# A change to a kernel

A Trainium2 kernel in raw Bass. Each change is traced through the code before it is run; then its result is given, and at the end why.

## The inputs

From the reference program:

~~~python
kernel_name = 'mk_gnn_ffn_d1_gnn_r8_1e4717'
~~~

The reference program's inputs, by name, type and shape:

~~~text
x: float32 [1250, 1024]
src: int32 [40000]
dst: int32 [40000]
L0_gnn_W_self0: float32 [1024, 1024]
L0_gnn_W_neigh0: float32 [1024, 1024]
L0_gnn_b0: float32 [1024]
L0_gnn_W_self1: float32 [1024, 1024]
L0_gnn_W_neigh1: float32 [1024, 1024]
L0_gnn_b1: float32 [1024]
L0_ffn_W1: float32 [4096, 1024]
L0_ffn_b1: float32 [4096]
L0_ffn_W2: float32 [1024, 4096]
L0_ffn_b2: float32 [1024]
~~~

## The kernel

This version passes the check below. Parts that the changes do not touch are left out, as marked.

~~~python
from contextlib import ExitStack
import concourse.bass as bass
from concourse import mybir
F32, F32R, BF16, FP16 = mybir.dt.float32, mybir.dt.float32r, mybir.dt.bfloat16, mybir.dt.float16
I32, I8, FP8 = mybir.dt.int32, mybir.dt.int8, mybir.dt.float8e4
ALU = mybir.AluOpType
ACT = mybir.ActivationFunctionType
AX = mybir.AxisListType.X
P = 128
N, D, H, E = 1250, 1024, 4096, 40000
NT = -(-N // P)
NPAD = NT * P
LAST = N - (NT - 1) * P
KD = D // P
KH = H // P
CH = 418
NW = 3 * CH
TAILC = NW - (NT - 1) * P
HALF = D // 2
QE = 4
GE = QE * P
NGRP = -(-E // GE)
FULLG = E // GE
WD = 50
NWIN = N // WD
WC = NT * WD
# ... lines 27 to 31 left out
WT = 4 * D * D // (P * D)
ds = bass.ds
def pairs(eng, count, body, first=1, last=0):
    for i in range(2 * first):
        body(i, i % 2)
    middle = (count - 2 * first - 2 * last) // 2
    if middle > 0:
        with eng.Fori(first, first + middle) as j:
            for u in range(2):
                body(2 * j + u, u)
    for i in range(2 * (first + max(middle, 0)), count):
        body(i, i % 2)
def gnn_ffn(nc, x, src, dst, Ws0, Wn0, b0, Ws1, Wn1, b1, W1, fb1, W2, fb2, out):
    with ExitStack() as ctx:
        base = -(-nc.sbuf_base // 32) * 32
        def at(name, shape, dt, offset):
            return nc.alloc_sbuf_tensor_at(name, shape, dt, offset=base + offset, align_bytes=4)
        def sem(name):
            return ctx.enter_context(nc.semaphore(name))
# ... lines 51 to 57 left out
        BLK = KD * NW * 4
        AT = at("AT", [P, NT, NW], F32R, 0)
# ... lines 60 to 86 left out
        dinvB = at("dinvB", [P, NW], F32, R2 + 20480 + 4 * NW)
        hx = at("hx", [P, 2, D], F32, R2 + 20480)
        hTs = [at("hTs_hi", [P, NW], F32R, R2 + 20480), at("hTs_lo", [P, NW], F32R, R2 + 20480 + 4 * NW)]
        R3 = max(R2 + 20480 + 8 * NW, q)
        wst = at("wst", [P, 2, D], F32, R3)
        wgt = at("wgt", [P, D], BF16, R3 + 8192)
        w8 = at("w8", [P, 2, D], FP8, R3 + 10240)
        junk = at("junk", [P, D], F32, R3 + 8192)
# ... lines 95 to 126 stand in the diff
            CO += -(-size // 8) * 8
            return t
        iota_l = const("iota_l", [P, P], BF16, 2 * P)
        iota_m = const("iota_m", [P, NT, WD], FP16, 2 * WC)
        lo = const("lo", [P, NGRP, QE], BF16, 2 * NGRP * QE)
        ident = const("ident", [P, P], F32, 512)
# ... lines 133 to 138 left out
        gval = const("gval", [P, 1], F32, 4)
        ext = const("ext", [P, 2], F32, 8)
        rel = const("rel", [P, 2, NWIN], F32, 8 * NWIN)
        rmax = const("rmax", [P, 1], F32, 8)
        bnd = const("bnd", [P, 3, NWIN], F32, 12 * NWIN)
        VP = 16
# ... lines 145 to 151 stand in the diff
        s2 = const("s2", [P, NT], F32, 40)
        lnv = const("lnv", [P, 6, NT], F32, 240)
        deg = const("deg", [P, NT], F32, 40)
        dinv = const("dinv", [P, NT], F32, 40)
        wabs = const("wabs", [P, 2 * WT], F32, 8 * WT)
        wsum = const("wsum", [P, 2], F32, 8)
# ... lines 158 to 164 left out
        gmax = const("gmax", [P, 8], F32, 32)
        l3 = const("l3", [P, 2, 4], F32, 32)
        assert CO >= R3 + 12288 and base + CO <= nc.sbuf_usable_end, (base + CO, nc.sbuf_usable_end)
        PS = ctx.enter_context(nc.psum_tensor("PS", [P, 8, 512], F32))
        S = {}
# ... lines 170 to 172 left out
        new("consts_ready", "idx_loaded", "x_loaded", "idx_float", "ecols_turned", "ecols_ready", "group_ranges",
            "ranges_turned", "tile_max", "tile_max_turned", "table_ready", "dve_small", "onehot_ready",
            "onehot_free", "counts_done", "atx_ready", "at_evicted", "keys_base", "keys_ready",
# ... lines 176 to 182 stand in the diff
            "nb_scaled", "ev_ready", "xb_ready", "x1_ready", "ln_stats", "ln_std", "ln_small", "hn2_ready",
            "qa_int", "qa_ready", "xq_turned", "w1p_loaded", "w2p_loaded", "fb1_loaded", "fb2_loaded",
            "xqr_ready", "xb2_ready", "f1_done", "pre_ready", "gel_ready", "amax_done", "gscale_ready",
            "q8b_ready", "qb_ready", "f2_done", "fo_ready", "wq_ready", "wq_mask", "pads_stored")
# ... lines 187 to 191 left out
        def met(eng):
            name = "met_sp" if eng is nc.sync else "met_dve" if eng is nc.vector else "met_pe"
            eng.sem_inc(S[name], 1)
# ... lines 195 to 199 left out
        hT_v = hT_d.rearrange("h (k p) n -> p h k n", p=P)
# ... lines 201 to 203 left out
        def _(sp):
# ... lines 205 to 222 left out
            def load_w0(m, part):
# ... lines 224 to 227 left out
                W = (Wn0, Ws0)[part].rearrange("(k p) n -> p k n", p=P)
                sp.dma_start(w0st[:], W[:, :, ds(m * P, P)]).then_inc(S["w0_loaded"], 16)
            def load_hst(f, u):
                if not (isinstance(f, int) and f == 0):
                    sp.wait_ge(S["hh_ready"], f)
                    sp.wait_ge(S["hl_ready"], f)
                sp.dma_start(hst[:], hn_t[:, :, ds(f * P, P)]).then_inc(S["hst_loaded"], 16)
                if isinstance(f, int) and f < 2:
                    load_w0(0, f)
                if isinstance(f, int) and f == 0:
                    sp.wait_ge(S["heavy_ready"], 1)
# ... lines 239 to 245 left out
            pairs(sp, KD, load_hst)
            sp.wait_ge(S["mT_hi_ready"], KD)
            sp.wait_ge(S["mT_lo_ready"], KD)
            def load_hx(t, u):
                if not (isinstance(t, int) and t < 2):
# ... lines 251 to 259 stand in the diff
                sp.wait_ge(S["hTs_lo_ready"], m + 1)
# ... lines 261 to 283 stand in the diff
                            sp.wait_ge(S["P_done"], NT * j + NT + n)
                        elif early:
                            sp.wait_ge(S["O_done"], NT * (j - 1) + NT + n)
                        elif is_o:
                            sp.wait_ge(S["O_done"], NT * j + n)
                        else:
                            sp.wait_ge(S["P_done"], NT * j + n)
                    for p in range(2):
                        sp.dma_start(hTr[:, u, p].bitcast(F32), hT_v[:, p, :, ds(t * P, P)]).then_inc(S[f"hTr_loaded{u}"], 16)
# ... lines 293 to 298 left out
                    if j or not early:
                        sp.wait_ge(S["x1_ready"], NT * j + t - 1)
                    rows = LAST if isinstance(t, int) and t == NT - 1 else P
                    sp.dma_start(xr[0:rows, u, :], x[ds(t * P, rows), HALF * j:HALF * j + HALF])\
                      .then_inc(S[f"xr_loaded{u}"], 16)
                    if j:
                        if not early:
                            sp.wait_ge(S[f"x1b_stored{u}"], 8 * (t - u))
# ... lines 307 to 312 left out
                def turn_xq(t):
                    sp.wait_ge(S["qa_ready"], t + 1)
                    met(sp)
                    sp.dma_start_transpose(xqT[:, :, ds(t * P, P)], qa[:].rearrange("p k c -> p (k c)"))\
                      .then_inc(S["xq_turned"], 16)
                def rest(t, u):
                    if isinstance(t, int) and t == 1:
                        load_tile(0, 0)
                        load_tile(1, 1)
                        if ph < 3:
                            load_w1(ph + 1, 0)
# ... lines 324 to 355 stand in the diff
                sp.dma_start(fx[:, u, :], x1_d[ds(t * P, P), :]).then_inc(S[f"fx_loaded{u}"], 16)
            def turn_q(t, u):
                sp.wait_ge(S["qb_ready"], 4 * t + 4)
# ... lines 359 to 362 left out
                sp.dma_start_transpose(qT[:, u], qb[:].rearrange("p k c -> p (k c)")).then_inc(S[f"qT_turned{u}"], 16)
            def store_out(t, u):
                rows = LAST if isinstance(t, int) and t == NT - 1 else P
                sp.wait_ge(S["fo_ready"], t + 1)
                sp.dma_start(out[ds(t * P, rows), :], fo[0:rows, u, :]).then_inc(S[f"out_stored{u}"], 16)
# ... lines 368 to 382 left out
        def _(g):
            small = [0]
            def chain(ins):
                small[0] += 1
                ins.then_inc(S["pool_small"], 1)
                g.wait_ge(S["pool_small"], small[0])
# ... lines 389 to 464 left out
            def o_step(j):
                def step(t, u):
                    early = isinstance(t, int) and t < 2
                    c = slice(HALF * j, HALF * j + HALF)
                    if j == 0 and not early:
                        g.wait_ge(S[f"x1a_stored{u}"], 8 * (t - u))
                    if j == 0:
                        g.wait_ge(S[f"xr_loaded{u}"], 8 * (t - u) + 16)
                    else:
                        g.wait_ge(S[f"xr_loaded{u}"], 8 * (t - u) + 96)
                    if early and t == 0 and j == 0:
                        g.wait_ge(S["b1_loaded"], 16)
                    g.tensor_tensor(xr[:, u, :], xr[:, u, :], b1bc[:, c], ALU.add).then_inc(S["xb_ready"], 1)
                    g.wait_ge(S["xb_ready"], NT * j + t + 1)
                    g.wait_ge(S["ev_ready"], NT * j + t + 1)
                    if j and not early:
                        g.wait_ge(S["hn2_ready"], t - 1)
                        g.wait_ge(S[f"x1b_stored{u}"], 8 * (t - u))
                    g.tensor_tensor(x1t[:, u, c], xr[:, u, :], ev[:, u, :], ALU.add).then_inc(S["x1_ready"], 1)
                    g.wait_ge(S["x1_ready"], NT * j + t + 1)
                    g.dma_start(x1_v[ds(t, 1), :, c].rearrange("a p d -> p (a d)"), x1t[:, u, c])\
                     .then_inc(S[f"x1{'ab'[j]}_stored{u}"], 16)
                    if j == 0:
                        wstep(t + 50, u, 1, 2)
                return step
            pairs(g, NT, o_step(0))
            for n in range(60, 64):
# ... lines 492 to 507 stand in the diff
        @block.scalar
        def _(act):
            act.wait_ge(S["consts_ready"], 2)
            act.activation(AT[:, :, N:NW], zeros[:, 0:NT * (NW - N)].rearrange("p (s c) -> p s c", s=NT), ACT.Copy)\
               .then_inc(S["at_evicted"], 1)
            def keys(w, u):
                act.activation(keyw[:, u], key0[:], ACT.Identity, bias=wneg0[:, ds(w, 1)]).then_inc(S["keys_ready"], 1)
# ... lines 515 to 522 left out
            act.activation(lnv[:, 0, :], s1[:], ACT.Copy, scale=-1.0 / D).then_inc(S["mean_ready"], 1)
# ... lines 524 to 542 left out
            def window(w, u, aw=0):
# ... lines 544 to 549 left out
                bank = PS[:, u, 0:WC].rearrange("p (s c) -> p s c", s=NT)
# ... lines 551 to 595 left out
            act.wait_ge(S["agg_done"], KD)
            for t in range(NT):
                n = TAILC if t == NT - 1 else P
                for b in range(2):
                    act.wait_ge(S["hn_turned"], 2 * t + b + 1)
# ... lines 601 to 612 stand in the diff
                act.wait_ge(S["d0_relu"], m + 1)
                if first:
                    act.wait_ge(S["hn_turned"], 2 * NT)
                else:
                    act.wait_ge(S["hT_stored"], 32 * m)
# ... lines 618 to 629 stand in the diff
                    if j:
                        act.wait_ge(S["O_done"], NT)
                    act.activation(Pm[0][:, ds(t, 1), :], PS[:, u, :], ACT.Copy).then_inc(S["P_hi_ready"], 1)
                if j == 0:
                    hi_w1(1)
# ... lines 635 to 637 left out
                def o_step(t, u):
                    act.wait_ge(S["O_done"], NT * j + t + 1)
                    if j or not (isinstance(t, int) and t < 2):
                        act.wait_ge(S["x1_ready"], NT * j + t - 1)
                    act.activation(ev[:, u, :], PS[:, 4 + u, :], ACT.Identity, scale=dinv[:, ds(t, 1)])\
                       .then_inc(S["nb_scaled"], 1)
                    if j and not (isinstance(t, int) and t == 0):
                        ln2(t - 1)
                def ln2(t):
# ... lines 647 to 650 left out
                    act.activation(q8a[:], hn2[:], ACT.Identity, scale=l2[:, 12:13]).then_inc(S["qa_int"], 1)
                pairs(act, NT, o_step)
                if j == 0:
                    hi_w1(3)
                else:
                    ln2(NT - 1)
            def quant(t, u, c):
                act.wait_ge(S["gscale_ready"], t + 1)
# ... lines 659 to 672 stand in the diff
            pairs(act, NT, ffn)
        @block.vector
        def _(v):
            small = [0]
            def chain(ins):
                small[0] += 1
                ins.then_inc(S["dve_small"], 1)
                v.wait_ge(S["dve_small"], small[0])
# ... lines 681 to 694 left out
            for w in range(2):
                ins = v.tensor_scalar(ranges[:, w * NWIN:(w + 1) * NWIN], rel[:, 0], gidx[:, w:w + 1], None, ALU.mult)
# ... lines 697 to 729 left out
            def onehots(t, u):
                first = v.value_load(tab[0:1, 0, ds(t, 1)], min_val=0, max_val=NGRP - 1)
                end = v.value_load(tab[0:1, 1, ds(t, 1)], min_val=1, max_val=NGRP)
                off = v.value_load(tab[0:1, 2, ds(t, 1)], min_val=2 * P - NGRP, max_val=2 * P + NWIN * NGRP)
                v.wait_ge(S["keys_ready"], t + 1)
                met(v)
                with v.Fori(first, end) as grp:
                    slot = v.snap((grp + off) % RING)
                    v.wait_ge(S["onehot_free"], grp + off + 1)
                    for h in range(QE):
                        ins = v.tensor_scalar(oh_m[:, ds(slot, 1), h, :], iota_m[:].rearrange("p s d -> p (s d)"),
                                              keyw[:, u, h, ds(grp, 1)], None, ALU.is_equal)
                    ins.then_inc(S["onehot_ready"], 1)
# ... lines 743 to 749 left out
            pairs(v, NWIN, onehots, first=1, last=1)
            v.wait_ge(S["hn_stored"], 16)
# ... lines 752 to 766 stand in the diff
                 .then_inc(S["wsum_ready"], 1)
            def weight_scales():
                v.wait_ge(S["wsum_spread"], 1)
                chain(v.tensor_scalar(wsc[:], PS[:, 6, 0:2], 1.0 / (H * D), EPS, ALU.mult, ALU.max))
# ... lines 771 to 774 left out
            def ternary(n, u, w):
                v.wait_ge(S[f"wst_loaded{u}"], 8 * (n - u) + 16)
                if not (isinstance(n, int) and n == 0):
                    v.wait_ge(S["wq_ready"], n)
                v.tensor_scalar(wgt[:], wst[:, u, :], wthr[:, w:w + 1], None, ALU.is_gt).then_inc(S["wq_mask"], 1)
                v.wait_ge(S["wq_mask"], n + 1)
                if not (isinstance(n, int) and n < 2):
                    v.wait_ge(S[f"w8_stored{u}"], 8 * (n - u))
                met(v)
                v.scalar_tensor_tensor(out=w8[:, u, :], in0=wst[:, u, :], scalar=wthr[:, 2 + w:3 + w], in1=wgt[:],
                                       op0=ALU.is_lt, op1=ALU.subtract, saturate=False).then_inc(S["wq_ready"], 1)
            def lo_hst(f, u):
                v.wait_ge(S["hh_ready"], f + 1)
                v.tensor_tensor(hl[:, u], hst[:], hh[:, u].bitcast(F32), ALU.subtract).then_inc(S["hl_ready"], 1)
# ... lines 789 to 796 left out
            def agg(f, u):
# ... lines 798 to 801 left out
                if not (isinstance(f, int) and f == 0):
                    v.wait_ge(S["mT_lo_ready"], f)
                v.wait_ge(S["agg_done"], f + 1)
                v.tensor_tensor(aggs[:].rearrange("p (c n) -> p c n", c=3), PS[:, 3 * u:3 * u + 3, 0:CH],
                                dinvB[:].rearrange("p (c n) -> p c n", c=3), ALU.mult).then_inc(S["aggs_ready"], 1)
                v.wait_ge(S["mT_hi_ready"], f + 1)
                v.tensor_tensor(mT[1][:, ds(f, 1), :], aggs[:].unsqueeze(1), mT[0][:, ds(f, 1), :].bitcast(F32),
                                ALU.subtract).then_inc(S["mT_lo_ready"], 1)
# ... lines 810 to 812 left out
            for t in range(NT):
                n = TAILC if t == NT - 1 else P
                for b in range(2):
                    v.wait_ge(S["hnT_hi_ready"], 2 * t + b + 1)
                    cols = slice(t * P, t * P + n)
                    v.tensor_tensor(hnT[1][:, 4 * b:4 * b + 4, cols],
# ... lines 819 to 824 stand in the diff
                    lo_w0(m + 1, 0)
                for i in range(5):
                    n = 5 * m + i
# ... lines 828 to 844 stand in the diff
                    step[0] += 1
                    ins.then_inc(S["ln_small"], 1)
                    v.wait_ge(S["ln_small"], LS * t + step[0])
                v.wait_ge(S[f"x1a_loaded{u}"], 8 * (t - u) + 16)
                v.wait_ge(S["x1_ready"], NT + t + 1)
# ... lines 850 to 867 left out
                chained(v.reciprocal(l2[:, 11:12], l2[:, 10:11]))
                chained(v.tensor_scalar(xsc[:, ds(t, 1)], l2[:, 10:11], wneg[:, 0:1], None, ALU.mult))
                chained(v.tensor_scalar(l2[:, 12:13], l2[:, 11:12], QB, None, ALU.mult))
                v.wait_ge(S["qa_int"], t + 1)
                if not (isinstance(t, int) and t == 0):
# ... lines 873 to 879 stand in the diff
                    v.tensor_tensor(Pm[1][:, ds(t, 1), :], PS[:, ds(u, 1), :], Pm[0][:, ds(t, 1), :].bitcast(F32),
# ... lines 881 to 892 stand in the diff
                    v.wait_ge(S["nb_scaled"], NT * j + t + 1)
                    v.tensor_tensor(ev[:, u, :], PS[:, 2 + u, :], ev[:, u, :], ALU.add).then_inc(S["ev_ready"], 1)
                    if j == 0:
                        ternary(t + 50, u, 1)
                    elif not (isinstance(t, int) and t == 0):
                        ln2(t - 1, 1 - u)
# ... lines 899 to 905 left out
            def add_out(t, u):
# ... lines 907 to 910 left out
                v.scalar_tensor_tensor(out=fo[:, u, :].rearrange("p (a n) -> p a n", a=2),
                                       in0=PS[:, 4 + 2 * u:6 + 2 * u, :], scalar=l3[:, u, 3:4],
                                       in1=fx[:, u, :].rearrange("p (a n) -> p a n", a=2),
                                       op0=ALU.mult, op1=ALU.add).then_inc(S["fo_ready"], 1)
# ... lines 915 to 922 stand in the diff
                    if c > 1 or not (isinstance(t, int) and t == 0):
                        v.wait_ge(S["gel_ready"], 8 * t + c - 1)
                    v.scalar_tensor_tensor(out=pre[:, c % 2, :], in0=PS[:, c % 4, :], scalar=xsc[:, ds(t, 1)],
                                           in1=fb1bc[:, cs], op0=ALU.mult, op1=ALU.add).then_inc(S["pre_ready"], 1)
# ... lines 927 to 931 left out
                def chained(ins):
                    step[0] += 1
                    ins.then_inc(S["dve_small"], 1)
# ... lines 935 to 939 left out
                v.tensor_scalar(l3[:, u, 1:2], l3[:, u, 0:1], QB, None, ALU.mult).then_inc(S["gscale_ready"], 1)
                for c in range(4):
# ... lines 942 to 945 left out
                    v.tensor_copy(qb[:, 8 * c:8 * c + 8, :].rearrange("p (c r) i -> p c r i", r=2),
                                  q8b[:, D * c:D * c + D].rearrange("p (c i r) -> p c r i", r=2, i=P))\
                     .then_inc(S["qb_ready"], 1)
                if not (isinstance(t, int) and t == 0):
# ... lines 950 to 956 stand in the diff
        @block.tensor
        def _(pe):
            pe.wait_ge(S["consts_ready"], 2)
            pe.wait_ge(S["idx_float"], 2)
            for w in range(2):
                for h in range(QE):
                    ins = pe.transpose(PS[:, 6 + w, h * P:(h + 1) * P], rawf[:, w, h * P:(h + 1) * P], ident[:])
                ins.then_inc(S["ecols_turned"], 1)
            pe.wait_ge(S["group_ranges"], 1)
            pe.transpose(PS[:, 0, 0:P], ranges[:], ident[:]).then_inc(S["ranges_turned"], 1)
            pe.wait_ge(S["tile_max"], 1)
            pe.transpose(PS[:, 1, 0:P], spread[:], ident[:]).then_inc(S["tile_max_turned"], 1)
            pe.wait_ge(S["table_ready"], 1)
            pe.sem_inc(S["onehot_ready"], 2 * P)
            pe.wait_ge(S["low_ready"], 1)
            def counts(t, u):
                first = pe.value_load(tab[0:1, 0, ds(t, 1)], min_val=0, max_val=NGRP - 1)
                end = pe.value_load(tab[0:1, 1, ds(t, 1)], min_val=1, max_val=NGRP)
                off = pe.value_load(tab[0:1, 2, ds(t, 1)], min_val=2 * P - NGRP, max_val=2 * P + NWIN * NGRP)
# ... lines 976 to 978 left out
                with pe.Fori(first, end) as grp:
                    slot = pe.snap((grp + off) % RING)
                    pe.wait_ge(S["onehot_ready"], grp + off + 1)
                    for h in range(QE):
                        ins = pe.matmul(PS[:, u, 0:WC], oh_l[:, ds(grp, 1), h, :], oh_m[:, ds(slot, 1), h, :],
                                        start=False, stop=False)
                    ins.then_inc(S["onehot_free"], 1)
                pe.matmul(PS[:, u, 0:WC], zeros[:, 0:P], zeros[:], start=False, stop=True).then_inc(S["counts_done"], 1)
# ... lines 987 to 991 left out
            for t in range(NT):
                ins = pe.matmul(PS[:, 5, t:t + 1], asum[:, t * P:(t + 1) * P], ones[:, 0:1], start=True, stop=True)
            ins.then_inc(S["deg_spread"], 1)
            pe.wait_ge(S["at_evicted"], NWIN + 1)
            def agg_step(exact):
                def agg(f, u):
                    if isinstance(f, int) and f == KD - 1:
                        pe.wait_ge(S["wsum_ready"], 1)
                        pe.matmul(PS[:, 6, 0:2], ones[:], wsum[:], start=True, stop=True).then_inc(S["wsum_spread"], 1)
                    pe.wait_ge(S["hh_ready"], f + 1)
# ... lines 1002 to 1007 stand in the diff
                                hT, cnt = part[:, u, s, :], AT[:, s, CH * c:CH * c + CH]
                                if exact:
                                    hT, cnt = hT.bitcast(F32), cnt.bitcast(F32)
                                ins = pe.matmul(PS[:, 3 * u + c, 0:CH], hT, cnt, start=(s == 0 and p == 0),
# ... lines 1012 to 1018 stand in the diff
                pairs(pe, KD, agg_step(True), last=1)
            with pe.Else():
                pairs(pe, KD, agg_step(False), last=1)
            def d0_k(part, u, k, act_T):
                for wp, ap in ((w0h, 0), (w0h, 1), (w0l, 0)):
                    for c in range(3):
                        ins = pe.matmul(PS[:, 3 * u + c, 0:CH], wp[:, part, k, :], act_T[ap][:, k, CH * c:CH * c + CH],
# ... lines 1026 to 1028 left out
            def turn_hn(t):
                pe.wait_ge(S[f"hx_loaded{t % 2}"], 16 * (t // 2 + 1))
                for b in range(2):
                    if t:
                        pe.wait_ge(S["hnT_lo_ready"], 2 * t - 1 + b)
                    for k in range(4):
                        ins = pe.transpose(PS[:, 6 + b, k * P:(k + 1) * P],
                                           hx[:, t % 2, (4 * b + k) * P:(4 * b + k + 1) * P], ident[:])
                    ins.then_inc(S["hn_turned"], 1)
            def d0(m, u):
# ... lines 1039 to 1066 stand in the diff
                def p_step(t, u):
                    pe.wait_ge(S[f"hTr_loaded{u}"],
# ... lines 1069 to 1075 stand in the diff
                    def step(t, u):
                        pe.wait_ge(S[f"hTr_loaded{u}"],
# ... lines 1078 to 1084 stand in the diff
                            for p in range(2):
                                cnt, part = atr[:, u, s, :], Pm[p][:, s, :]
                                if exact:
                                    cnt, part = cnt.bitcast(F32), part.bitcast(F32)
                                ins = pe.matmul(PS[:, 4 + u, :], cnt, part,
                                                start=(s == 0 and p == 0), stop=(s == NT - 1 and p == 1))
                        ins.then_inc(S["O_done"], 1)
                    return step
                pe.wait_ge(S["w1l_ready"], 4 * j + 4)
                pe.wait_ge(S["P_lo_ready"], NT * (j + 1))
                with pe.If(flag):
# ... lines 1096 to 1102 stand in the diff
            def ffn2(t, u):
                if isinstance(t, int) and t == 0:
                    pe.wait_ge(S["w2p_loaded"], 16 * (D // P))
# ... lines 1106 to 1109 left out
                for kt in range(KH):
                    for n in range(2):
                        ins = pe.matmul(PS[:, 4 + 2 * u + n, :], qT[:, u, kt, :],
                                        W2b[:, kt // 2, 512 * n:512 * n + 512, kt % 2],
                                        start=(kt == 0), stop=(kt == KH - 1))
                ins.then_inc(S["f2_done"], 1)
            def ffn(t, u):
                pe.wait_ge(S["xqr_ready"], t + 1)
                for c in range(8):
# ... lines 1119 to 1124 stand in the diff
                                        start=(kt == 0), stop=(kt == KD - 1))
                    ins.then_inc(S["f1_done"], 1)
                if not (isinstance(t, int) and t == 0):
                    ffn2(t - 1, 1 - u)
            pairs(pe, NT, ffn)
# ... lines 1130 to 1147 left out
~~~

## The check

Each version is built for the chip and then run in the instruction-level simulator with its race detector on. The run must end, and the outputs must be finite and agree with the reference within bounds. A version can fail by a data race, a semaphore race, a deadlock, NaN or inf, wrong values, a read of memory that it has not written, or a refusal by the build. The simulator fills memory that was never written with NaN and refuses most reads of bytes that still belong to an earlier tile. The race detector takes semaphore waits and drains, with what follows from them, as order. Queue order serves between TensorE's matmuls and transposes, except in the row-tile case below; on another engine it does not order a compute instruction's write after an earlier compute instruction's read, whatever the distance. It also counts as data races, when nothing orders them, two engines on one PSUM bank and 32-partition quadrant, reads included; two matmuls from different row tiles of one tiling mode into one bank and quadrant; and two Pool instructions in which different Q7 cores both read or both write the same 16 partitions, the cores being counted from each operand's start partition. A wait on an engine's compute instruction covers its earlier compute instructions. Most reads of SBUF or PSUM bytes last written under another tensor's name are refused, padding included.

## Change 1, to the kernel above

~~~diff
--- before.py
+++ after.py
@@ -95,32 +95,32 @@
         asum = at("asum", [P, NPAD], F32, R3 + 8192)
         CO = R3 + 8192 + 4 * NPAD
         Pm = [at("P_hi", [P, NT, HALF], F32R, 0), at("P_lo", [P, NT, HALF], F32R, 20480)]
-        W1x = [[at(f"W1{c}_{p}", [P, KD, HALF], F32R, 40960 + 32768 * i + 16384 * q)
-                for q, p in enumerate(("hi", "lo"))] for i, c in enumerate("ns")]
-        w1st = at("w1st", [P, KD // 2, HALF], F32, 106496)
-        hTr = at("hTr", [P, 2, 2, KD, P], F32R, 114688)
-        atr = at("atr", [P, 2, NT, P], F32R, 131072)
-        xr = at("xr", [P, 2, HALF], F32, 141312)
-        ev = at("ev", [P, 2, HALF], F32, 145408)
-        x1t = at("x1t", [P, 2, D], F32, 149504)
-        hn2 = at("hn2", [P, D], F32, 157696)
-        q8a = at("q8a", [P, D], I8, 161792)
-        qa = at("qa", [P, KD, P], BF16, 162816)
+        W1x = [[at(f"W1{c}_{p}", [P, KD, HALF], F32R, off + 16384 * q) for q, p in enumerate(("hi", "lo"))]
+               for c, off in (("n", 80896), ("s", 40960))]
+        hn2 = at("hn2", [P, D], F32, 73728)
+        q8a = at("q8a", [P, D], I8, 77824)
+        qa = at("qa", [P, KD, P], BF16, 78848)
+        w1st = at("w1st", [P, KD // 2, HALF], F32, 113664)
+        hTr = at("hTr", [P, 2, 2, KD, P], F32R, 121856)
+        atr = at("atr", [P, 2, NT, P], F32R, 138240)
+        xr = at("xr", [P, 2, HALF], F32, 148480)
+        ev = at("ev", [P, 2, HALF], F32, 152576)
+        x1t = at("x1t", [P, 2, D], F32, 156672)
         b1bc = at("b1bc", [P, D], F32, 164864)
         xqT = at("xqT", [P, KD, NPAD], BF16, 168960)
-        W1p = at("W1p", [P, KD // 2, H], BF16, 40960)
+        assert BLK * 2 <= 80896 and 168960 + 20480 <= R3
         W2p = at("W2p", [P, KH // 2, D], BF16, 0)
-        fb1bc = at("fb1bc", [P, H], F32, 73728)
-        gel = at("gel", [P, 2, H], F32, 90112)
-        q8b = at("q8b", [P, H], I8, 122880)
-        qb = at("qb", [P, KH, P], BF16, 126976)
-        qT = at("qT", [P, 2, KH, P], BF16, 135168)
-        pre = at("pre", [P, 2, 512], F32, 151552)
-        xqr = at("xqr", [P, 2, KD, P], BF16, 155648)
-        fx = at("fx", [P, 2, D], F32, 159744)
+        fx = at("fx", [P, 2, D], F32, 32768)
+        fb1bc = at("fb1bc", [P, H], F32, 40960)
+        gel = [at("gel0", [P, H], F32, 57344), at("gel1", [P, H], F32, 121856)]
+        W1p = at("W1p", [P, KD // 2, H], BF16, 80896)
+        pre = at("pre", [P, 2, 512], F32, 113664)
+        xqr = at("xqr", [P, 2, KD, P], BF16, 117760)
+        qb = at("qb", [P, KH, P], BF16, 138240)
+        q8b = at("q8b", [P, H], I8, 148480)
+        qT = at("qT", [P, 2, KH, P], BF16, 152576)
         fb2bc = at("fb2bc", [P, D], F32, R3)
         fo = at("fo", [P, 2, D], F32, R3 + 4096)
-        assert 159744 + 8192 <= 168960 and 168960 + 20480 <= R3
         def const(name, shape, dt, size):
             nonlocal CO
             t = at(name, shape, dt, CO)
@@ -145,7 +145,7 @@
         vis = const("vis", [P, 2, VP + NWIN], F32, 8 * (VP + NWIN))
         tab = const("tab", [P, 3, NWIN], I32, 12 * NWIN)
         part = const("part", [P, 5, WD], F32, 20 * WD)
-        fmin = const("fmin", [P, 2], F32, 8)
+        dmax = const("dmax", [P, 2], F32, 8)
         heavy = const("heavy", [P, 1], I32, 4)
         epsc = const("epsc", [P, 1], F32, 8)
         s1 = const("s1", [P, NT], F32, 40)
@@ -176,7 +176,7 @@
             "asum_ready", "asum_tree", "at_cleared", "heavy_ready", "at_reloaded", "sums_done",
             "mean_ready", "var_ready", "std_ready", "rstd_ready", "hn_ready", "hn_stored", "abs_done", "deg_spread",
             "dinvB_ready", "wsum_ready", "wsum_spread", "wscale_ready",
-            "hst_loaded", "hh_ready", "hl_ready", "agg_done", "aggs_ready", "mT_hi_ready", "mT_lo_ready",
+            "hst_loaded", "hh_ready", "hl_ready", "agg_done", "aggs_ready", "self_done", "mT_hi_ready", "mT_lo_ready",
             "w0_loaded", "w0h_ready", "w0l_ready", "d0_part_done", "d0_relu", "hTs_hi_ready", "hTs_lo_ready",
             "hT_stored", "hn_turned", "hnT_hi_ready", "hnT_lo_ready", "b0_loaded", "b1_loaded",
             "w1_loaded", "w1h_ready", "w1l_ready", "P_done", "P_hi_ready", "P_lo_ready", "O_done",
@@ -251,9 +251,25 @@
                     sp.wait_ge(S["hn_turned"], 2 * t - 2)
                 sp.dma_start(hx[:, u, :], hn_d[ds(t * P, P), :]).then_inc(S[f"hx_loaded{u}"], 16)
             pairs(sp, NT, load_hx)
+            def load_w1(use, q):
+                if use or q:
+                    sp.wait_ge(S["w1h_ready"], 2 * use + q)
+                    sp.wait_ge(S["w1l_ready"], 2 * use + q)
+                W = (Wn1, Ws1)[use % 2].rearrange("(k p) n -> p k n", p=P)
+                c = HALF * (use // 2)
+                sp.dma_start(w1st[:], W[:, 4 * q:4 * q + 4, c:c + HALF]).then_inc(S["w1_loaded"], 16)
             def d0(m, u):
-                last = isinstance(m, int) and m == KD - 1
-                if not last:
+                if isinstance(m, int) and m == KD - 1:
+                    sp.wait_ge(S["d0_part_done"], 2 * KD - 1)
+                    load_w1(0, 0)
+                    sp.wait_ge(S["hT_stored"], 32 * (KD - 1))
+                    for t in range(2):
+                        for p in range(2):
+                            sp.dma_start(hTr[:, t, p, 0:KD - 1].bitcast(F32), hT_v[:, p, 0:KD - 1, t * P:t * P + P])\
+                              .then_inc(S[f"hTr_loaded{t}"], 16)
+                    load_w1(0, 1)
+                    sp.dma_start(b1bc[:], b1.partition_broadcast(P)).then_inc(S["b1_loaded"], 16)
+                else:
                     load_w0(m + 1, 0)
                     load_w0(m + 1, 1)
                 sp.wait_ge(S["hTs_hi_ready"], m + 1)
@@ -261,23 +277,15 @@
                 for p in range(2):
                     sp.dma_start(hT_d[p, ds(m * P, P), 0:NW], hTs[p][:].bitcast(F32)).then_inc(S["hT_stored"], 16)
             pairs(sp, KD, d0, first=1, last=1)
-            def load_w1(use, q):
-                if use or q:
-                    sp.wait_ge(S["w1h_ready"], 2 * use + q)
-                    sp.wait_ge(S["w1l_ready"], 2 * use + q)
-                W = (Wn1, Ws1)[use % 2].rearrange("(k p) n -> p k n", p=P)
-                c = HALF * (use // 2)
-                sp.dma_start(w1st[:], W[:, 4 * q:4 * q + 4, c:c + HALF]).then_inc(S["w1_loaded"], 16)
+            sp.wait_ge(S["hT_stored"], 32 * KD)
             sp.wait_ge(S["d0_part_done"], 2 * KD)
-            load_w1(0, 0)
-            load_w1(0, 1)
-            sp.dma_start(b1bc[:], b1.partition_broadcast(P)).then_inc(S["b1_loaded"], 16)
-            sp.wait_ge(S["hT_stored"], 32 * KD)
             sp.wait_ge(S["pads_stored"], 48)
             for ph in range(4):
                 j, is_o = ph // 2, ph % 2
                 def load_tile(t, u):
                     early = isinstance(t, int) and t < 2
+                    if early and ph == 0:
+                        return
                     if ph or not early:
                         n = t - 1
                         if early and is_o:
@@ -324,32 +332,39 @@
                             load_w1(ph + 1, 1)
                         else:
                             for s in range(2):
-                                sp.wait_ge(S[f"w8_stored{s}"], 16 * WT)
+                                sp.wait_ge(S[f"w8_stored{s}"], 16 * (WT // 2))
                             for c in range(H // 512):
                                 sp.dma_start_transpose(W1p[:, :, 512 * c:512 * c + 512],
                                                        w8_d[0][512 * c:512 * c + 512, :])\
                                   .then_inc(S["w1p_loaded"], 16)
                     elif not isinstance(t, int) or t > 1:
                         load_tile(t, u)
-                        if ph == 3:
-                            turn_xq(t - 2)
+                        if ph == 3 and not (isinstance(t, int) and t < 3):
+                            turn_xq(t - 3)
                 if ph == 3:
                     for s in range(2):
                         sp.wait_ge(S[f"x1a_stored{s}"], 16 * (NT // 2))
-                pairs(sp, NT, rest, first=1, last=1)
-                if ph == 3:
-                    turn_xq(NT - 2)
-                    turn_xq(NT - 1)
+                pairs(sp, NT, rest, first=2, last=1)
+            turn_xq(NT - 3)
+            sp.wait_ge(S["self_done"], 2 * NT)
+            sp.dma_start(fb1bc[:], fb1.partition_broadcast(P)).then_inc(S["fb1_loaded"], 16)
+            for s in range(2):
+                sp.wait_ge(S[f"w8_stored{s}"], 16 * WT)
+            sp.dma_start(fb2bc[:], fb2.partition_broadcast(P)).then_inc(S["fb2_loaded"], 16)
+            turn_xq(NT - 2)
             sp.wait_ge(S["O_done"], 2 * NT)
-            sp.dma_start(fb1bc[:], fb1.partition_broadcast(P)).then_inc(S["fb1_loaded"], 16)
-            sp.dma_start(fb2bc[:], fb2.partition_broadcast(P)).then_inc(S["fb2_loaded"], 16)
-            for c in range(D // P):
+            def turn_w2(c):
                 sp.dma_start_transpose(W2p[:, :, P * c:P * c + P], w8_2[P * c:P * c + P, :])\
                   .then_inc(S["w2p_loaded"], 16)
+            for c in range(4):
+                turn_w2(c)
+            turn_xq(NT - 1)
+            for c in range(4, D // P):
+                turn_w2(c)
             for u in range(2):
                 sp.wait_ge(S[f"x1b_stored{u}"], 16 * (NT // 2))
             sp.wait_ge(S["x1_ready"], 2 * NT)
-            sp.wait_ge(S["xq_turned"], 16 * NT)
+            sp.wait_ge(S["qa_ready"], NT)
             def load_fx(t, u):
                 if not (isinstance(t, int) and t < 2):
                     sp.wait_ge(S["fo_ready"], t - 1)
@@ -492,16 +507,22 @@
                 wstep(n, n % 2, 1, 2 if n < 62 else False)
             for u in range(2):
                 g.wait_ge(S[f"x1a_stored{u}"], 16 * (NT // 2))
-            pairs(g, NT, o_step(1))
-            g.wait_ge(S["fb2_loaded"], 16)
-            for u in range(2):
-                g.wait_ge(S[f"x1b_stored{u}"], 16 * (NT // 2))
-            g.wait_ge(S["qa_ready"], NT)
-            def f_step(t, u):
+            def fix_xq(t, u):
                 g.wait_ge(S["xq_turned"], 16 * (t + 1))
                 if not (isinstance(t, int) and t < 2):
                     g.wait_ge(S["f1_done"], 8 * (t - 1))
                 g.tensor_copy(xqr[:, u], xqT[:, :, ds(t * P, P)]).then_inc(S["xqr_ready"], 1)
+            right = o_step(1)
+            def o_last(t, u):
+                if isinstance(t, int) and t == NT - 2:
+                    fix_xq(0, 0)
+                    fix_xq(1, 1)
+                right(t, u)
+            pairs(g, NT, o_last, first=1, last=1)
+            g.wait_ge(S["fb2_loaded"], 16)
+            def f_step(t, u):
+                if not (isinstance(t, int) and t < 2):
+                    fix_xq(t, u)
                 g.wait_ge(S[f"fx_loaded{u}"], 8 * (t - u) + 16)
                 g.tensor_tensor(fx[:, u, :], fx[:, u, :], fb2bc[:], ALU.add).then_inc(S["xb2_ready"], 1)
             pairs(g, NT, f_step)
@@ -601,12 +622,19 @@
                     act.activation(hnT[0][:, 4 * b:4 * b + 4, t * P:t * P + n],
                                    PS[:, 6 + b, :].rearrange("p (s c) -> p s c", c=P)[:, :, 0:n], ACT.Copy)\
                        .then_inc(S["hnT_hi_ready"], 1)
+            def hi_w1(use):
+                for q in range(2):
+                    act.wait_ge(S["w1_loaded"], 16 * (2 * use + q + 1))
+                    act.activation(W1x[use % 2][0][:, 4 * q:4 * q + 4, :], w1st[:], ACT.Copy)\
+                       .then_inc(S["w1h_ready"], 1)
             act.wait_ge(S["b0_loaded"], 16)
             def d0(m, u):
                 first = isinstance(m, int) and m == 0
                 if not (isinstance(m, int) and m == KD - 1):
                     hi_w0(m + 1, 0)
                     hi_w0(m + 1, 1)
+                else:
+                    hi_w1(0)
                 act.wait_ge(S["d0_part_done"], 2 * m + 2)
                 acc = PS[:, 3 * u:3 * u + 3, 0:CH]
                 act.activation(acc, acc, ACT.Relu, bias=b0c[:, ds(m, 1)]).then_inc(S["d0_relu"], 1)
@@ -618,12 +646,6 @@
                 act.activation(hTs[0][:].rearrange("p (c n) -> p c n", c=3), acc, ACT.Copy)\
                    .then_inc(S["hTs_hi_ready"], 1)
             pairs(act, KD, d0, first=1, last=1)
-            def hi_w1(use):
-                for q in range(2):
-                    act.wait_ge(S["w1_loaded"], 16 * (2 * use + q + 1))
-                    act.activation(W1x[use % 2][0][:, 4 * q:4 * q + 4, :], w1st[:], ACT.Copy)\
-                       .then_inc(S["w1h_ready"], 1)
-            hi_w1(0)
             for j in range(2):
                 def p_step(t, u):
                     act.wait_ge(S["P_done"], NT * j + t + 1)
@@ -659,14 +681,16 @@
                 if not (isinstance(t, int) and t == 0):
                     act.wait_ge(S["qb_ready"], 4 * t - 3 + c // 2)
                 cs = slice(512 * c, 512 * c + 512)
-                act.activation(q8b[:, cs], gel[:, u, cs], ACT.Identity, scale=l3[:, u, 1:2])\
+                act.activation(q8b[:, cs], gel[u][:, cs], ACT.Identity, scale=l3[:, u, 1:2])\
                    .then_inc(S["q8b_ready"], 1)
             def ffn(t, u):
                 for c in range(8):
                     act.wait_ge(S["pre_ready"], 8 * t + c + 1)
                     if c == 0 and not (isinstance(t, int) and t < 2):
                         act.wait_ge(S["amax_done"], 8 * (t - 1))
-                    act.activation(gel[:, u, 512 * c:512 * c + 512], pre[:, c % 2, :], ACT.Gelu)\
+                    if c == 0 and isinstance(t, int) and t == 0:
+                        act.wait_ge(S["x1_ready"], 2 * NT)
+                    act.activation(gel[u][:, 512 * c:512 * c + 512], pre[:, c % 2, :], ACT.Gelu)\
                        .then_inc(S["gel_ready"], 1)
                 for c in range(8):
                     quant(t, u, c)
@@ -752,15 +776,14 @@
             for c in range(3):
                 v.wait_ge(S["deg_spread"], c + 1)
                 chain(v.tensor_scalar(dinvB[:, CH * c:CH * c + CH], PS[:, 2 + c, 0:CH], 1.0, None, ALU.max))
+            chain(v.tensor_reduce(dmax[:, 0:1], dinvB[:], AX, ALU.max))
+            chain(v.tensor_scalar(dmax[:, 1:2], dmax[:, 0:1], 4000.0, None, ALU.is_gt))
+            chain(v.tensor_copy(heavy[:], dmax[:, 1:2]))
+            v.sem_inc(S["heavy_ready"], 1)
             chain(v.reciprocal(dinvB[:], dinvB[:]))
-            v.sem_inc(S["dinvB_ready"], 1)
-            chain(v.tensor_reduce(fmin[:, 0:1], dinvB[:], AX, ALU.min))
-            chain(v.tensor_scalar(fmin[:, 1:2], fmin[:, 0:1], 1.0 / 4000, None, ALU.is_lt))
-            v.tensor_copy(heavy[:], fmin[:, 1:2]).then_inc(S["heavy_ready"], 1)
             v.wait_ge(S["deg_spread"], 4)
             chain(v.tensor_scalar(dinv[:], PS[:, 5, 0:NT], 1.0, None, ALU.max))
-            chain(v.reciprocal(dinv[:], dinv[:]))
-            v.sem_inc(S["dinv_ready"], 1)
+            v.reciprocal(dinv[:], dinv[:]).then_inc(S["dinv_ready"], 1)
             def weight_sums():
                 v.wait_ge(S["abs_done"], 2 * WT)
                 v.tensor_reduce(wsum[:], wabs[:].rearrange("p (w t) -> p w t", w=2), AX, ALU.add)\
@@ -819,6 +842,12 @@
                                     PS[:, 6 + b, :].rearrange("p (s c) -> p s c", c=P)[:, :, 0:n],
                                     hnT[0][:, 4 * b:4 * b + 4, cols].bitcast(F32), ALU.subtract)\
                      .then_inc(S["hnT_lo_ready"], 1)
+            def lo_w1(use):
+                for q in range(2):
+                    v.wait_ge(S["w1h_ready"], 2 * use + q + 1)
+                    rows = slice(4 * q, 4 * q + 4)
+                    v.tensor_tensor(W1x[use % 2][1][:, rows, :], w1st[:], W1x[use % 2][0][:, rows, :].bitcast(F32),
+                                    ALU.subtract).then_inc(S["w1l_ready"], 1)
             def d0(m, u):
                 last = isinstance(m, int) and m == KD - 1
                 if not last:
@@ -828,17 +857,13 @@
                     ternary(n, (u + i) % 2, 1 if isinstance(n, int) and n >= WT else 0)
                     if i == 1 and not last:
                         lo_w0(m + 1, 1)
+                if last:
+                    lo_w1(0)
                 v.wait_ge(S["hTs_hi_ready"], m + 1)
                 v.tensor_tensor(hTs[1][:].rearrange("p (c n) -> p c n", c=3), PS[:, 3 * u:3 * u + 3, 0:CH],
                                 hTs[0][:].rearrange("p (c n) -> p c n", c=3).bitcast(F32), ALU.subtract)\
                  .then_inc(S["hTs_lo_ready"], 1)
             pairs(v, KD, d0, first=1, last=1)
-            def lo_w1(use):
-                for q in range(2):
-                    v.wait_ge(S["w1h_ready"], 2 * use + q + 1)
-                    rows = slice(4 * q, 4 * q + 4)
-                    v.tensor_tensor(W1x[use % 2][1][:, rows, :], w1st[:], W1x[use % 2][0][:, rows, :].bitcast(F32),
-                                    ALU.subtract).then_inc(S["w1l_ready"], 1)
             def ln2(t, u):
                 step = [0]
                 def chained(ins):
@@ -873,7 +898,6 @@
                     v.wait_ge(S["xq_turned"], 16 * t)
                 v.tensor_copy(qa[:].rearrange("p (c r) i -> p c r i", r=2),
                               q8a[:].rearrange("p (c i r) -> p c r i", r=2, i=P)).then_inc(S["qa_ready"], 1)
-            lo_w1(0)
             for j in range(2):
                 def p_step(t, u):
                     v.wait_ge(S["P_hi_ready"], NT * j + t + 1)
@@ -881,12 +905,11 @@
                                     ALU.subtract).then_inc(S["P_lo_ready"], 1)
                     if j == 0:
                         ternary(t + 40, u, 1)
+                    elif isinstance(t, int):
+                        ternary(60 + (t if t < 2 else t - NT + 4), u, 1)
                 if j == 0:
                     lo_w1(1)
-                else:
-                    for n in range(60, 64):
-                        ternary(n, n % 2, 1)
-                pairs(v, NT, p_step, first=0)
+                pairs(v, NT, p_step, first=j, last=j)
                 if j == 0:
                     lo_w1(2)
                 def o_step(t, u):
@@ -915,8 +938,6 @@
             def ffn(t, u):
                 if isinstance(t, int) and t == 0:
                     v.wait_ge(S["fb1_loaded"], 16)
-                    for s in range(2):
-                        v.wait_ge(S[f"x1b_stored{s}"], 16 * (NT // 2))
                 for c in range(8):
                     cs = slice(512 * c, 512 * c + 512)
                     v.wait_ge(S["f1_done"], 8 * t + c + 1)
@@ -950,7 +971,7 @@
                     add_out(t - 1, 1 - u)
             def amax(t, u, c):
                 v.wait_ge(S["gel_ready"], 8 * t + c + 1)
-                v.tensor_reduce(gmax[:, c:c + 1], gel[:, u, 512 * c:512 * c + 512], AX, ALU.max,
+                v.tensor_reduce(gmax[:, c:c + 1], gel[u][:, 512 * c:512 * c + 512], AX, ALU.max,
                                 apply_absolute_value=True).then_inc(S["amax_done"], 1)
             pairs(v, NT, ffn)
             add_out(NT - 1, 1)
@@ -1002,6 +1023,8 @@
                     pe.wait_ge(S["hl_ready"], f + 1)
                     if not (isinstance(f, int) and f < 2):
                         pe.wait_ge(S["aggs_ready"], f - 1)
+                    if isinstance(f, int) and f == 1:
+                        pe.wait_ge(S["dinv_ready"], 1)
                     for s in range(NT):
                         for p, part in enumerate((hh, hl)):
                             for c in range(3):
@@ -1012,7 +1035,7 @@
                                                 stop=(s == NT - 1 and p == 1))
                     ins.then_inc(S["agg_done"], 1)
                 return agg
-            pe.wait_ge(S["dinv_ready"], 1)
+            pe.wait_ge(S["heavy_ready"], 1)
             flag = pe.value_load(heavy[0:1, 0:1], min_val=0, max_val=1)
             with pe.If(flag):
                 pe.wait_ge(S["at_reloaded"], 16)
@@ -1039,28 +1062,29 @@
                 for part, act_T in enumerate((mT, hnT)):
                     pe.wait_ge(S["w0h_ready"], 2 * m + part + 1)
                     pe.wait_ge(S["w0l_ready"], 2 * m + part + 1)
-                    if part == 0 and isinstance(m, int) and m == 0:
-                        pe.wait_ge(S["mT_lo_ready"], KD)
-                    elif part == 0 and not (isinstance(m, int) and m < 2):
+                    if part == 0 and not (isinstance(m, int) and m < 2):
                         pe.wait_ge(S["hTs_lo_ready"], m - 1)
                     for k in range(KD):
                         if part == 0 and isinstance(m, int) and m == 0:
-                            turn_hn(k)
+                            pe.wait_ge(S["mT_lo_ready"], k + 1)
+                            if k > 1:
+                                turn_hn(k - 2)
                         ins = d0_k(part, u, k, act_T)
                     if part == 0:
                         ins.then_inc(S["d0_part_done"], 1)
                         if isinstance(m, int) and m == 0:
-                            for t in range(KD, NT):
+                            for t in range(KD - 2, NT):
                                 turn_hn(t)
                             pe.wait_ge(S["hnT_lo_ready"], 2 * NT)
                 ins.then_inc(S["d0_part_done"], 1)
             pairs(pe, KD, d0)
             pe.wait_ge(S["hTs_lo_ready"], KD)
             for j in range(2):
-                def self_product(bank, u, W):
+                def self_product(bank, u, W, first=False):
                     for k in range(KD):
                         for hp, wp in ((0, 0), (0, 1), (1, 0)):
-                            ins = pe.matmul(PS[:, bank, :], hTr[:, u, hp, k, :], W[wp][:, k, :],
+                            hT = hTs[hp][:, u * P:u * P + P] if first and k == KD - 1 else hTr[:, u, hp, k, :]
+                            ins = pe.matmul(PS[:, bank, :], hT, W[wp][:, k, :],
                                             start=(k == 0 and hp == 0 and wp == 0),
                                             stop=(k == KD - 1 and hp == 1))
                     return ins
@@ -1069,7 +1093,7 @@
                                16 * (t - u) + 32 + 320 * j)
                     if j or not (isinstance(t, int) and t < 2):
                         pe.wait_ge(S["P_lo_ready"], NT * j + t - 1)
-                    self_product(u, u, W1x[0]).then_inc(S["P_done"], 1)
+                    self_product(u, u, W1x[0], j == 0 and isinstance(t, int) and t < 2).then_inc(S["P_done"], 1)
                 pe.wait_ge(S["w1l_ready"], 4 * j + 2)
                 pairs(pe, NT, p_step, first=1 - j)
                 def o_step(exact):
@@ -1078,7 +1102,7 @@
                                    16 * (t - u) + 192 + 320 * j)
                         if j or not (isinstance(t, int) and t < 2):
                             pe.wait_ge(S["ev_ready"], NT * j + t - 1)
-                        self_product(2 + u, u, W1x[1])
+                        self_product(2 + u, u, W1x[1]).then_inc(S["self_done"], 1)
                         pe.wait_ge(S[f"atr_loaded{u}"],
                                    8 * (t - u) + 16 + 80 * j)
                         for s in range(NT):
@@ -1096,7 +1120,6 @@
                     pairs(pe, NT, o_step(True), first=1 - j)
                 with pe.Else():
                     pairs(pe, NT, o_step(False), first=1 - j)
-            pe.wait_ge(S["ev_ready"], 2 * NT)
             pe.wait_ge(S["w1p_loaded"], 16 * (H // 512))
             W1b = W1p[:].bitcast(FP8).rearrange("p c (h r) -> p c h r", r=2)
             W2b = W2p[:].bitcast(FP8).rearrange("p c (h r) -> p c h r", r=2)
@@ -1119,6 +1142,8 @@
                     if c >= 4 or not (isinstance(t, int) and t == 0):
                         pe.wait_ge(S["pre_ready"], 8 * t + c - 3)
                         met(pe)
+                    elif c >= 2:
+                        pe.wait_ge(S["ev_ready"], 2 * NT - 3 + c)
                     for kt in range(KD):
                         ins = pe.matmul(PS[:, c % 4, :], xqr[:, u, kt, :],
                                         W1b[:, kt // 2, 512 * c:512 * c + 512, kt % 2],
~~~

### Trace

1. Hunks in order.
- Layout: W1n moves to 80896, W1s moves to 40960; hn2, q8a, qa, w1st, hTr, atr, xr, ev, x1t, and the FFN buffers move; `gel` becomes two tensors.
- `fmin` becomes `dmax`; semaphore `self_done` is added.
- SP: the last `d0` trip loads w1st, hTr tiles 0 and 1 (k 0..6) and b1bc early; `rest` uses first=2; `turn_xq` lags by 3; the fb1, fb2 and W2 loads are re-ordered.
- Pool: `fix_xq` for tiles 0 and 1 moves into `o_last`.
- ACT: `hi_w1(0)` moves into the last `d0`; `gel[u]`; an `x1_ready` wait is added.
- DVE: `heavy_ready` comes before the reciprocals, `dinvB_ready` is dropped, `lo_w1(0)` moves into `d0`, ternaries 60..63 spread over `p_step`, x1b waits dropped.
- PE: `heavy_ready` replaces `dinv_ready`, which moves to f=1; d0 m=0 waits `mT_lo_ready` per k; `turn_hn` lags by 2; hTs serves as the k=7 operand; `self_done`; `ev_ready` waits per c.

2. Layout by bytes: W1s 40960..73728, hn2 ..77824, q8a ..78848, qa ..80896, W1n ..113664, w1st ..121856, hTr ..138240, atr ..148480, xr ..152576, ev ..156672, x1t ..164864, b1bc ..168960. No overlap within the phase. BLK = 8*1254*4 = 40128, so `BLK * 2` = 80256 <= 80896 holds. FFN: fx 32768..40960, fb1bc ..57344, gel0 ..73728, W1p 80896..113664, pre ..117760, xqr ..121856, gel1 ..138240, qb ..146432, q8b 148480..152576, qT ..168960. Disjoint.

3. Do the early FFN writes meet live readers? fb1bc over W1s hi follows `self_done` 20, the last W1s read. gel0 and q8b over W1s lo and xr follow `x1_ready` 20 on ACT. W1p over W1n follows `load_tile(1,1)` in ph 3, which waits P_done 10+10+0 = 20. W2p and fx follow O_done 20. These close.

4. Can the `self_done` wait stall? Tile 9 needs ev_ready 18, which is DVE trip 7; that trip sits behind ln2(5), which needs `turn_xq(4)`, issued at SP trip 7. `turn_xq(7)` needs qa_ready 8, which needs xq_turned 16*7, supplied by `turn_xq(6)` at trip 9. No cycle.

5. FFN banks without the removed `ev_ready` wait: c=0 and 1 use banks 0 and 1, whose P readers ended before `P_lo_ready` 20. c=2 waits ev_ready 19 (tile 8, bank 2) and c=3 waits 20 (tile 9, bank 3). Closed.

6. heavy: `dmax > 4000` is the same test as `1/d < 1/4000`. PE agg f=0 uses banks 0..2; DVE's dinvB reads of banks 2..4 precede `heavy_ready`. f=1 uses 3..5 and now waits `dinv_ready`, which covers the read of bank 5. Closed. Whether any unprinted line waits `dinvB_ready` is not shown; no printed line does.

7. hTr early: two DMAs of 16 give 32 per slot, matching `16 * (t - u) + 32`. k=7 is absent from those DMAs, and `first and k == KD - 1` reads hTs columns u*128 instead, written for m=7 and covered by `hTs_lo_ready` KD. Closed.

8. d0 at m=0. Removed: `pe.wait_ge(S["mT_lo_ready"], KD)`. Now k=0 waits `mT_lo_ready` 1, k=1 waits 2, up to k=7 waiting 8. That suffices for reading mT slice k. The removed wait also covered PSUM. d0 writes `PS[:, 3 * u + c, 0:CH]` with u=0: banks 0, 1, 2. The last agg trip on those banks is f=6 (u=0). DVE reads them: `PS[:, 3 * u:3 * u + 3, 0:CH]`, incrementing `aggs_ready` to 7.

9. Which PE wait requires aggs_ready 7? Agg f=7 waits `aggs_ready` f-1 = 6, so only the reads of f=0..5 are covered. d0 m=0 part 0 then waits w0h_ready 1, w0l_ready 1 and mT_lo_ready 1. mT_lo_ready 1 follows aggs f=0 only. mT_lo_ready 7, the first to follow the f=6 read, is waited at k=6. `turn_hn(0)` at k=2 waits hx_loaded, which SP issues after `mT_lo_ready` KD, but k=0 and k=1 have already issued six matmuls each to banks 0..2, the first with a start.

10. Could w0l_ready 1 cover it by DVE order? w0st is one buffer, and SP loads part 1 in `load_hst` at f=1, which must follow the lo read of part 0; hst 2 queues behind on SP. So lo part 0 belongs before agg 2, well before the f=6 read. Could hl_ready 8, waited by agg 7, cover it? That depends on where DVE calls `lo_hst(7)`, in unprinted lines. Likely `lo_hst(7)` runs before the read of f=6; on that reading it does not cover it. The Trainium skill's PSUM page says a TensorE write and a VectorE read in one bank and quadrant collide and must be guarded by semaphore. So the f=6 read and d0's first matmuls stand unordered.

11. b1bc early: its DMA follows w1h_ready 1 and w1l_ready 1, not `d0_part_done` 16. hTs at R2+20480 leaves 20480 bytes at R2, the size of w0st plus w0h plus w0l (4096+8192+8192). The assert 189440 <= R3 puts R2 near 160512 unless q sets R3, and b1bc 164864..168960 would then touch the w0 buffers while part 1 of m=7 still reads them. Addresses are unprinted, so this is a second suspicion of the same kind.

12. Weighing: data flow, counts and the FFN overlays close. The fault forecast is the lost PSUM guard on banks 0..2 at d0 m=0, k=0, met before the possible b1bc overlap; both are unordered accesses. Values would probably still be right in time, so the race detector is forecast to report first.

Verdict before the run: it fails with a data race (chance of passing: 14 in 100).

### Result

The version failed with a data race.

~~~text
PsumBankConflict: PSUM bank conflict (core 0): PE WRITE(PS) and the earlier DVE READ(PS) both use PSUM bank 0, partitions 0-31, and nothing orders them: the earlier instruction is DVE instruction #481 and engine PE is only synchronized with DVE instructions through #480.
Prior Instruction I-3346 : DVE TensorTensor wait:S[agg_done]>=7 out=[dt.float32@aggs_70_set:[[1254, 128], [1, 1254]]] in=[dt.float32@PS_set:[[4096, 128], [512, 3], [1, 418]], dt.float32@dinvB_71_set:[[1254, 128], [1, 1254]]] op=AluOpType.mult  update:S[aggs_ready]++1
Current Instruction I-6056 :  PE Matmult wait:S[mT_lo_ready]>=1 out=[dt.float32@PS_set:[[4096, 128], [1, 418]]] in=[dt.float32r@mT_hi_65_set:[[10032, 128], [1, 418]], dt.float32r@w0h_68_set:[[2048, 128], [1, 128]]] start_tensor_calc=True stop_tensor_calc=False tile_size=(128, 128) tile_position=(0, 0) 
~~~

## Trying a fix

Steps 8 and 9 found it. DVE instruction #481, I-3346, waiting `agg_done` 7, is the f=6 read; I-6056, waiting `mT_lo_ready` 1, is d0's k=0 matmul on bank 0. The repair can make PE wait `aggs_ready` `KD - 1` once before that matmul.

~~~diff
--- before.py
+++ after.py
@@ -1063,4 +1063,6 @@
                     pe.wait_ge(S["w0h_ready"], 2 * m + part + 1)
                     pe.wait_ge(S["w0l_ready"], 2 * m + part + 1)
+                    if part == 0 and isinstance(m, int) and m == 0:
+                        pe.wait_ge(S["aggs_ready"], KD - 1)
                     if part == 0 and not (isinstance(m, int) and m < 2):
                         pe.wait_ge(S["hTs_lo_ready"], m - 1)
~~~

`aggs_ready` 7 follows the last read of banks 0 to 2. Increment 8 follows the increments counted, since DVE agg f=7 waits `mT_lo_ready` 7, and nothing before increment 7 needs d0. Banks 3 to 5 stay guarded by `mT_lo_ready` 8 at k=7. The per-k waits remain. A hidden b1bc overlap is the main risk, but w0 loads begin while hh and hl live, so w0 likely lies outside their 20480 bytes. Chance of passing: 86 in 100.

The patched version failed with a data race.

~~~text
RaceCondition: Single-core race (core 0)
WRITE(b1bc_95) without proper synchronization with prior op READ(w0h_68) which is PE instruction #2132, but this WRITE is only synchronized with PE instructions through #2126. The current op is SDMA packets on HWDGE queue of SP (qSPDynamicHW) engines 0,1,2,3,4,5,6,7,8,9,10,11,12,13,14,15 (#86 on engine 0).
Prior Instruction I-6721 :  PE Matmult out=[dt.float32@PS_set+2560:[[4096, 128], [1, 418]]] in=[dt.float32r@hnT_lo_63_set+836:[[10032, 128], [1, 418]], dt.float32r@w0h_68_set+1024:[[2048, 128], [1, 128]]] start_tensor_calc=False stop_tensor_calc=False tile_size=(128, 128) tile_position=(0, 0) 
[cut]
~~~

### A second try, on top of the first

The PSUM conflict at d0's first matmul is not reported again; an overlap it hid now shows, the one step 11 suspected. The prior I-6721 is PE instruction #2132. Its `w0h` offset 1024 is part 1, k=0; `hnT_lo` +836 is c=2 and PS +2560 is bank 5: the sixth matmul of part 1 at m=7. The first is #2127, so the write's coverage through #2126 ends exactly at `d0_part_done` 15. The rest of the message is cut. Change 1 moved the `b1bc` load ahead of the `d0_part_done` `2 * KD` wait; its `w1h_ready` and `w1l_ready` waits order no part 1 read. The load must follow count 16, which covers every PE read of `w0h` and `w0l`. Moving only this DMA keeps the early w1st and hTr loads.

~~~diff
--- before.py
+++ after.py
@@ -269,5 +269,4 @@
                               .then_inc(S[f"hTr_loaded{t}"], 16)
                     load_w1(0, 1)
-                    sp.dma_start(b1bc[:], b1.partition_broadcast(P)).then_inc(S["b1_loaded"], 16)
                 else:
                     load_w0(m + 1, 0)
@@ -280,4 +279,5 @@
             sp.wait_ge(S["hT_stored"], 32 * KD)
             sp.wait_ge(S["d0_part_done"], 2 * KD)
+            sp.dma_start(b1bc[:], b1.partition_broadcast(P)).then_inc(S["b1_loaded"], 16)
             sp.wait_ge(S["pads_stored"], 48)
             for ph in range(4):
~~~

Count 16 follows the last matmul of d0, so no read of the w0 buffers remains when `b1bc` is written; their fills on ACT and DVE precede those matmuls. `b1_loaded` still reaches 16 once, and Pool waits for it only in `o_step(0)`, after P work that does not need it. The w1st and hTr loads stood ahead of this DMA on SP and were not reported. The remaining risk is a later fault in the FFN overlays or in left-out lines. Chance of passing: 85 in 100.

The patched version passed the check.

The run confirms that neither fault is reported any more and that every printed check passes; the patched version was not run on a chip. The order after `aggs_ready` 7 and the order after `d0_part_done` 16 are both needed, and the patch makes both, so it cures both faults. It gives up the early `b1bc` load. That DMA also stands behind `hT_stored` `32 * KD`, which the overlap does not require; moving that wait below it would also serve. The first try's "w0 likely lies outside" guessed at left-out lines, and its comfort was refuted. The second try's statement that Pool waits for `b1_loaded` only in `o_step(0)` rests in part on Pool lines that are left out.

## Why change 1 failed

The deciding rule comes from the first message and the Trainium skill's PSUM page: a TensorE write and a VectorE read in one bank and quadrant need a semaphore. That page says hardware does not arbitrate, so the missing guard can harm a chip. How often it would do so was not tested. Before the change, the full `mT_lo_ready` count protected these banks, since DVE raises it after its reads of them.

The second rule is that a DMA into bytes that an operand also occupies must wait for the last earlier matmul that reads those bytes. Before the change, the wait for the full `d0_part_done` count stood ahead of the `b1bc` load.

The trace in hindsight. The verdict was right, by the right cause: steps 8 and 9 decided it. Step 11 was right about a second fault, which the second run showed once the first was mended.

Step 9 is false in "six matmuls each": `d0_k` runs three operand pairs over three c, so nine per k. Step 11 does not show "R2 near 160512" from the assert: that gives only a lower bound, 189440 - 20480 - 10032 = 158928, if q does not set R3. The figure 160512 is four times BLK and may be right, but the line that sets R2 is not printed. The run shows that `b1bc` and `w0h` overlap, not where R2 lies.

Step 10 rested on left-out DVE lines for where `lo_hst(7)` runs; the first message settles that nothing covered the read.

To carry over. When one full-count wait is split into per-slice waits, list the PSUM banks the consumer writes, and check that each earlier ScalarE or VectorE access to those banks is still covered before the first matmul that writes the same bank and quadrant. When a load moves ahead of a wait, check every buffer that shares its bytes for reads and writes that the wait covered.
